# A change to a kernel

A Trainium2 kernel in raw Bass for eight cores. Each change is traced through the code before it is run; then its result is given, and at the end why.

## The inputs

From the reference program:

~~~python
kernel_name = 'mk_adj_resnorm_d1_adj_r2_a68433'
_drawn_inputs = setup_inputs
def setup_inputs(seed: int=0):
    np.random.seed(seed)
    _w = jnp.asarray
    def _rec_inputs():
        import jax
        import jax.numpy as jnp
        _gk = jax.random.key(seed)
        x = 7.22e-05 + 1 * jax.random.normal(jax.random.fold_in(_gk, 1), (3327, 512), jnp.float32)
        _w = (1.0 + jnp.arange(3327, dtype=jnp.float32)) ** (-0.5)
        _w = _w / _w.mean()
        _pij = jnp.clip(0.00480914 * _w[:, None] * _w[None, :], 0.0, 1.0)
        _a = jax.random.uniform(jax.random.fold_in(_gk, 2), (3327, 3327)) < _pij
        adj = _a.astype(jnp.int32)
        return (x, adj)
    x, adj = _rec_inputs()
    def _L0_gnn_setup():
        import jax, jax.numpy as jnp
        import numpy as np
        N, D, O = (4096, 512, 512)
        key = jax.random.key(seed)
        ks = jax.random.split(key, 6)
        s = 1.0 / np.sqrt(D)
        x = jax.random.normal(ks[0], (N, D), dtype=jnp.float32)
        adj = jax.random.randint(ks[1], (N, N), 0, 2, dtype=jnp.int32)
        Wf = jax.random.normal(ks[2], (D, D), dtype=jnp.float32) * s
        Wg = jax.random.normal(ks[3], (D, D), dtype=jnp.float32) * s
        W = jax.random.normal(ks[4], (D, O), dtype=jnp.float32) * s
        bf = jnp.zeros((D,), dtype=jnp.float32)
        bg = jnp.zeros((D,), dtype=jnp.float32)
        bW = jnp.zeros((O,), dtype=jnp.float32)
        return {'x': x, 'adj': adj, 'Wf': Wf, 'bf': bf, 'Wg': Wg, 'bg': bg, 'W': W, 'bW': bW}
    _L0_gnn_all = _L0_gnn_setup()
    _L0_gnn_in = {k: v for k, v in _L0_gnn_all.items() if k in ('Wf', 'bf', 'Wg', 'bg', 'W', 'bW')}
    del _L0_gnn_all
    return {'x': x, 'adj': adj, 'L0_gnn_Wf': _L0_gnn_in['Wf'], 'L0_gnn_bf': _L0_gnn_in['bf'], 'L0_gnn_Wg': _L0_gnn_in['Wg'], 'L0_gnn_bg': _L0_gnn_in['bg'], 'L0_gnn_W': _L0_gnn_in['W'], 'L0_gnn_bW': _L0_gnn_in['bW']}
def setup_inputs(seed=0):
    import zlib
    import numpy as np
    out = dict(_drawn_inputs(seed))
    spreads = {'L0_gnn_bf': (0.0, 0.1), 'L0_gnn_bg': (0.0, 0.46), 'L0_gnn_bW': (0.0, 0.1)}
    factors = {}
    for name, (base, spread) in spreads.items():
        noise = np.random.default_rng([zlib.crc32(name.encode()), seed]).standard_normal(out[name].shape)
        drawn = base * np.exp(spread * noise) if base else spread * noise
        out[name] = jnp.asarray(drawn.astype(out[name].dtype))
    for name, factor in factors.items():
        out[name] = (out[name] * factor).astype(out[name].dtype)
    return out
~~~

## The kernel

This version passes the check below. Parts that the changes do not touch are left out, as marked.

~~~python
from contextlib import ExitStack
import concourse.bass as bass
from concourse import mybir
ALU = mybir.AluOpType
ACT = mybir.ActivationFunctionType
AX = mybir.AxisListType
F32 = mybir.dt.float32
F32R = mybir.dt.float32r
F16 = mybir.dt.float16
BF16 = mybir.dt.bfloat16
I32 = mybir.dt.int32
NCORES = 8
P = 128
EPS = 1e-5
TOP = 14
PSCALE = float(2 ** TOP)
MASKED = float(2.0 ** 126)
PAD_BIAS = -1e30
LEAST_MAX = float(2.0 ** -30)
EXPONENT_BITS = 0x7F800000
HALF_BIAS = float(127 << 22)
SCALE_BITS = float((TOP + 2 * 127) << 23)
def gnn_kernel(nc, fq, xT, x_nat, adjT, x_rows, WgT, W, bW, out):
    KC, _, D = WgT.shape
    NQ = x_rows.shape[0]
    T = 2 * x_nat.shape[0]
    FQ = NQ + D + 2
    assert fq.shape[2] == FQ
    HQ = NQ // 2
    QT = HQ // 2
    ROWS = [min(P, NQ - i * P) for i in range(-(-NQ // P))]
    NR = len(ROWS)
    NPAIR = T // 2
    assert NQ == 4 * QT and NR == 4 and ROWS[-1] < P and T % 2 == 0 and KC * P == D
    SUM_GROWTH = 2.0 ** -12
    assert T * P < 2 ** 12
    XPIECES = [(0, 2), (2, 4), (4, 6), (6, 8), (8, 10), (10, 12), (12, 14), (14, 18), (18, 22), (22, T)]
    XGROUPS = [(0, 2), (2, 4), (4, 6), (6, len(XPIECES))]
    NX, NG = len(XPIECES), len(XGROUPS)
    ACT_PIECES = 8
    GROUP_PAIRS = [XPIECES[b - 1][1] // 2 for _, b in XGROUPS]
    X_JOINS, W_JOIN, NJ = (0, 1, 2, 3), 4, 5
    ADJ_RING, SIGN_RING, V_RING, E_RING, SLOTS = 4, 3, 4, 6, 3
    END_GROUPS = (4, 2, 2)
    END_TILES = sum(END_GROUPS)
    START_TILES = 12
    TAIL_TILES = 4
    WARM_UP = 9
    REST_ORDER = (2, 3, 0, 1)
    DENSE = (0.73105858, -1.37795275)
    HALVES = ((0, HQ), (HQ, NQ))
    FULL = (T - END_TILES) // 2
    units = [(2 * p, 2, 0, NQ) for p in range(FULL)]
    for lo, hi in HALVES:
        units += [(T - sum(END_GROUPS[g:]), n, lo, hi) for g, n in enumerate(END_GROUPS)]
    NU = len(units)
    HALF_UNITS = (NU - FULL) // 2
    LAST_UNIT = (FULL + HALF_UNITS - 1, NU - 1)
    soft = [(a, 2, lo, hi) for lo, hi in HALVES for a in range(0, START_TILES, 2)]
    SPLIT_SOFT = len(soft) // 2
    soft += [(a, 2, 0, NQ) for a in range(START_TILES, T, 2)]
    NS = len(soft)
    V_EARLY = START_TILES // 2 + 2
    with ExitStack() as ctx:
        def sb(name, shape, dt):
            return ctx.enter_context(nc.sbuf_tensor(name, shape, dt))
        def sem(name):
            return ctx.enter_context(nc.semaphore(name))
        with nc.sbuf_tensor("fq_r", [P, 2, KC - 1, NQ + D], F32R) as rounded:
            fq_r = rounded
            with nc.sbuf_tensor("wg_r", [P, 2, KC, D], F32R) as rounded:
                wg_r = rounded
        xs = sb("xs", [P, T, 2, D], F16)
        V = sb("V", [P, T, 2, D], F16)
        xs_late = xs[:, T - 8:T, :, :].rearrange("p t s d -> p (t s d)")
        spare = xs_late.bitcast(F32)
        x_all = V[:, :, :, :].rearrange("p t s d -> p t (s d)").bitcast(F32)
        S = sb("S", [P, T, NQ], F32)
        att = S[:, :, :].rearrange("p t n -> p (t n)").bitcast(F16).rearrange("p (t h s n) -> p t h s n", t=T, h=2, s=2)
        adj_t = sb("adj_t", [P, ADJ_RING, 2, NQ], I32)
        sign = sb("sign", [P, SIGN_RING, 2 * NQ], BF16)
        with nc.sbuf_tensor("f_r", [P, 2, KC, NQ], F32R) as rounded:
            f_r = rounded
        v32 = sb("v32", [P, V_RING, 2, D], F32)
        qs = sb("qs", [P, 2, KC, NQ], F16)
        nb = sb("nb", [P, NQ], F32)
        row = sb("row", [P, NQ], F32)
        W_n = sb("W_n", [P, KC, D], F32)
        ident = sb("ident", [P, P], F32)
        ones = sb("ones", [P, P], F32)
        dense = sb("dense", [P, P // 2, 2], F32)
        S_flat = S[:, :, :].rearrange("p t n -> p (t n)")
        def in_S(start, chunks, width):
            return S_flat[:, start:start + chunks * width].rearrange("p (c n) -> p c n", c=chunks)
        fq_s = in_S(0, KC, FQ)
        xq_s, Wf_s = fq_s[:, :, 0:NQ], fq_s[:, :, NQ:NQ + D]
        bf_c, bg_c = fq_s[:, :, NQ + D], fq_s[:, :, NQ + D + 1]
        WgT_s = in_S(KC * FQ, KC, D)
        f32 = in_S(KC * (FQ + D), KC, NQ)
        fbg = in_S(KC * (FQ + D + NQ), KC, NQ)
        xs_flat = xs[:, :, :, :].rearrange("p t s d -> p (t s d)").bitcast(F32)
        E_SIZE = 2 * NQ
        E = xs_flat[:, 0:E_RING * E_SIZE].rearrange("p (r n) -> p r n", r=E_RING)
        W_AT = E_RING * E_SIZE
        Ws = xs_flat[:, W_AT:W_AT + KC * D].bitcast(F16).rearrange("p (s c d) -> p s c d", s=2, c=KC)
        assert W_AT + KC * D <= 2 * FULL * D
        Y_AT = 2 * FULL * D
        y = xs_flat[:, Y_AT:Y_AT + NR * D].rearrange("p (h d) -> p h d", h=NR)
        bWs = xs_flat[:, Y_AT + NR * D:Y_AT + (NR + 1) * D]
        u_s = qs
        xq_r, Wf_r = fq_r[:, :, :, 0:NQ], fq_r[:, :, :, NQ:NQ + D]
        fq_hi32 = fq_r[:, 0, :, :].bitcast(F32)
        wg_hi32, f_hi32 = (half[:, 0, :, :].bitcast(F32) for half in (wg_r, f_r))
        neg_bg = sb("neg_bg", [P, KC], F32)
        X_STAT = 0
        XQ_STAT, WF_STAT, WG_STAT, W_STAT = (NX + i * KC for i in range(4))
        stats = sb("stats", [P, W_STAT + KC], F32)
        peak = sb("peak", [P, NJ, 5], F32)
        sc = sb("sc", [P, 32], F32)
        floored = sb("floored", [P, 5, 2], F32)
        pad_bias = sb("pad_bias", [P, 1], F32)
        neg_half = sb("neg_half", [P, 1], F32)
        table_loaded = sb("table_loaded", [P, 1], F32)
        top_col = sb("top_col", [P, NQ // QT], F32)
        fin = sb("fin", [P, 5, NR], F32)
        RECIPROCAL, FACTOR, RSTD, VARIANCE, SHIFT = range(5)
        ps = ctx.enter_context(nc.psum_tensor("ps", [P, 8, 512], F32))
        F_BANK, Q_BANK, NB_BANK = 0, 4, 0
        M_BANK = (4, 5)
        U_BANKS, SUM_BANK = (0, 2, 3, 1), 7
        LAST = NR - 1
        SHORT = ROWS[LAST]
        STRIP = D // 2
        assert SHORT == 32
        Y_PARTS = [(0, P, D, 4), (1, P, D, 5), (2, P, D, 6), (LAST, 2 * SHORT, STRIP, 7)]
        top = ps[:, 6:8, 0:NQ]
        total = top
        bn6 = sb("bn6", [P, len(Y_PARTS) + 1, 6], F32)
        bn2 = sb("bn2", [P, NR, 2], F32)
        f_in = [sem(f"f_in{k}") for k in range(KC)]
        wg_in = [sem(f"wg_in{k}") for k in range(KC)]
        w_in, bW_in, y_in = sem("w_in"), sem("bW_in"), sem("y_in")
        x_in = [sem(f"x_in{n}") for n in range(NX)]
        adj_in = [sem(f"adj_in{n}") for n in range(ADJ_RING)]
        v_in = [sem(f"v_in{n}") for n in range(V_RING)]
        ident_zeroed, ident_ready, ones_ready, half_ready, dense_ready = (sem("ident_zeroed"), sem("ident_ready"),
                                                             sem("ones_ready"), sem("half_ready"), sem("dense_ready"))
        fbg_parts = sem("fbg_parts")
        xq_hi, Wf_hi, xq_lo, Wf_lo = sem("xq_hi"), sem("Wf_hi"), sem("xq_lo"), sem("Wf_lo")
        wg_hi, wg_lo, f_hi, f_lo = sem("wg_hi"), sem("wg_lo"), sem("f_hi"), sem("f_lo")
        nbg_ready, fbg_ready, f_done, f_ready = sem("nbg_ready"), sem("fbg_ready"), sem("f_done"), sem("f_ready")
        q_done, q_hi, q_lo, nb_done, nb_ready = sem("q_done"), sem("q_hi"), sem("q_lo"), sem("nb_done"), sem("nb_ready")
        peak_ready, peak_laid, peak_joined = sem("peak_ready"), sem("peak_laid"), sem("peak_joined")
        x_bounds, prep = sem("x_bounds"), sem("prep")
        x_scaled, q_scaled, w_scaled = sem("x_scaled"), sem("q_scaled"), sem("w_scaled")
        v_scale_ready = sem("v_scale_ready")
        xs_scaled, xs_hi, xs_lo = sem("xs_scaled"), sem("xs_hi"), sem("xs_lo")
        v_scaled, v_hi, v_lo_early, v_lo = sem("v_scaled"), sem("v_hi"), sem("v_lo_early"), sem("v_lo")
        scores_done, evacuated, sign_ready, masked = (sem("scores_done"), sem("evacuated"), sem("sign_ready"),
                                                      sem("masked"))
        topped, folded, row_top, turned = sem("topped"), sem("folded"), sem("row_top"), sem("turned")
        col_ready, m_spread = sem("col_ready"), sem("m_spread")
        lowered, exp_done = sem("lowered"), sem("exp_done")
        att_hi, att_lo = sem("att_hi"), sem("att_lo")
        summed, row_total, sum_done, factor_ready = sem("summed"), sem("row_total"), sem("sum_done"), sem("factor_ready")
        W_scaled, W_hi, W_lo, u_done, u_hi, u_lo = (sem("W_scaled"), sem("W_hi"), sem("W_lo"), sem("u_done"),
# ... lines 167 to 175 left out
        mX = (mQ_parts, *mX[1:])
        mXq, mWf, mWg, mBf = range(mQ_parts + 1, mQ_parts + 5)
        out_unit, exponent = (6 + 3 * NG + i for i in range(2))
        def col(k):
            return sc[:, k:k + 1]
        def group_of(pair):
            return len([end for end in GROUP_PAIRS if end <= pair])
        def slot_bank(u):
            return {NU - 2: U_BANKS[3], NU - 1: M_BANK[1]}.get(u, 2 * ((u + 1) % SLOTS))
        def slot_of(u):
            a, n, lo, hi = units[u]
            bank = slot_bank(u)
            banks = -(-n * (hi - lo) // 512) if hi - lo < NQ else n
            flat = ps[:, bank:bank + banks, :].rearrange("p b n -> p (b n)")
            return flat.rearrange("p (t n) -> p t n", n=512 if hi - lo == NQ else 256)[:, 0:n, 0:hi - lo]
        JOIN_PARTS = ([(2, 0, 1), (3, 1, 5)], [(1, 0, 1)], [(slot_bank(3), 0, 1)], [(slot_bank(5), 0, 1)],
                      [(slot_bank(FULL), 0, 1)])
        U_FREE = [max(u for u in range(NU) if slot_bank(u) <= bank < slot_bank(u) + max(units[u][1] // 2, 1)) + 1
                  if bank not in M_BANK else NU for bank in U_BANKS]
        assert U_FREE == [NU - 3, NU - 2, NU - 2, NU - 1]
        def strip(h):
            return slice(h * SHORT, (h + 1) * SHORT), slice(h * STRIP, (h + 1) * STRIP)
        def tiles_of(buf, unit):
            a, n, lo, hi = unit
            return buf[:, a:a + n, lo:hi]
        def ring(buf, k, unit):
            a, n, lo, hi = unit
            return buf[:, k, 0:n * (hi - lo)].rearrange("p (t n) -> p t n", t=n)
        def spread_over(vec, unit):
            a, n, lo, hi = unit
            return vec[:, lo:hi].unsqueeze(1).to_broadcast([P, n, hi - lo])
        def weights(unit, half):
            a, n, lo, hi = unit
            h = slice(lo // HQ, hi // HQ)
            return att[:, a:a + n, h, half, :].rearrange("p t h n -> p (t h) n")
        def halved(ap, unit):
            return ap.rearrange("p t (h n) -> p (t h) n", n=HQ)
        def adj_slot(pair):
            return (pair - NPAIR) % ADJ_RING
        def v_split_of(pair):
            return (v_lo_early, pair + 1) if pair < V_EARLY else (v_lo, pair - V_EARLY + 1)
        def use_of(pair):
            return len([p for p in range(pair + 1) if adj_slot(p) == adj_slot(pair)])
        block = ctx.enter_context(nc.Block())
        @block.sync
        def _(sp):
            for k in range(KC):
                sp.dma_start(fq_s[:, k, :], fq[k, :, :]).then_inc(f_in[k], 16)
            def load_wg(k):
                sp.dma_start(WgT_s[:, k, :], WgT[k, :, :]).then_inc(wg_in[k], 16)
            def load_x(n):
                a, b = XPIECES[n]
                sp.dma_start(x_all[:, a:b, :].rearrange("p (r t) d -> p r (t d)", t=2),
                             xT[a // 2:b // 2, :, :].rearrange("r p d -> p r d")).then_inc(x_in[n], 16)
            def load_adj(pair):
                sp.dma_start(adj_t[:, adj_slot(pair), :, :], adjT[pair, :, :, :]).then_inc(
                    adj_in[adj_slot(pair)], 16)
            def load_v(pair):
                sp.dma_start(v32[:, pair % V_RING, :, :], x_nat[pair, :, :, :]).then_inc(
                    v_in[pair % V_RING], 16)
# ... lines 236 to 248 left out
            def load_next_v(pair):
                sp.wait_ge(*v_split_of(pair - V_RING))
                load_v(pair)
# ... lines 252 to 258 left out
            sp.wait_ge(scores_done, NU)
            for i, n in enumerate(ROWS):
                if i < LAST:
                    sp.dma_start(y[:, i, :], x_rows[i * P:i * P + n, :]).then_inc(y_in, 16)
# ... lines 263 to 266 left out
            for pair in range(2 * V_RING - 1, NPAIR):
                load_next_v(pair)
            for i, n in enumerate(ROWS):
                if i < LAST:
                    sp.wait_ge(out_ready, i + 1)
                    sp.dma_start(out[i * P:i * P + n, :], y[:, i, :]).then_inc(stored, 16)
            part, columns = strip(0)
            sp.wait_ge(last_out_ready, 1)
            sp.dma_start(out[LAST * P:NQ, columns], y[part, LAST, 0:STRIP]).then_inc(stored, 16)
            sp.wait_ge(stored, 16 * (NR + 1))
        @block.gpsimd
        def _(pool):
            nc.gpsimd.memset(ident[:, :], 0.0).then_inc(ident_zeroed, 1)
            pool.wait_ge(ident_zeroed, 1)
            nc.gpsimd.affine_select(out=ident[:, :], in_=ident[:, :], compare_op=ALU.not_equal, fill=1.0, base=0,
                                    pattern=[[-1, P]], channel_multiplier=1).then_inc(ident_ready, 1)
            nc.gpsimd.memset(neg_half[:, :], -0.5).then_inc(half_ready, 1)
            for k in range(1, KC):
                pool.wait_ge(Wf_hi, k)
                nc.gpsimd.tensor_tensor(Wf_r[:, 1, k - 1, :], Wf_s[:, k, :], fq_hi32[:, k - 1, NQ:NQ + D],
                                        ALU.subtract).then_inc(Wf_lo, 1)
            for k in range(KC):
                pool.wait_ge(wg_hi, k + 1)
                nc.gpsimd.tensor_tensor(wg_r[:, 1, k, :], WgT_s[:, k, :], wg_hi32[:, k, :],
                                        ALU.subtract).then_inc(wg_lo, 1)
            pool.wait_ge(f_hi, KC)
            for i, m in enumerate(REST_ORDER):
                pool.wait_ge(f_ready, i + 1)
                nc.gpsimd.tensor_tensor(f_r[:, 1, m, :], f32[:, m, :], f_hi32[:, m, :],
                                        ALU.subtract).then_inc(f_lo, 1)
            pool.wait_ge(fbg_parts, KC)
            nc.gpsimd.tensor_tensor(fbg[:, 0:2, :], fbg[:, 0:2, :], fbg[:, 2:4, :], ALU.add).then_inc(fbg_parts, 1)
            for pair in range(NPAIR):
                pool.wait_ge(xs_hi, pair + 1)
                tiles = slice(2 * pair, 2 * pair + 2)
                nc.gpsimd.tensor_tensor(xs[:, tiles, 1, :], x_all[:, tiles, :], xs[:, tiles, 0, :],
                                        ALU.subtract).then_inc(xs_lo, 1)
                if pair == 0:
                    pool.wait_ge(fbg_parts, KC + 1)
                    nc.gpsimd.tensor_tensor(fbg[:, 0, :], fbg[:, 0, :], fbg[:, 1, :], ALU.add).then_inc(fbg_ready, 1)
            for pair in range(V_EARLY):
                pool.wait_ge(v_hi, pair + 1)
                tiles = slice(2 * pair, 2 * pair + 2)
                nc.gpsimd.tensor_tensor(V[:, tiles, 1, :], v32[:, pair % V_RING, :, :], V[:, tiles, 0, :],
                                        ALU.subtract).then_inc(v_lo_early, 1)
            pool.wait_ge(y_in, 16 * (NR + 1))
            pool.wait_ge(bW_in, 16)
            for i in range(LAST):
                nc.gpsimd.tensor_tensor(y[:, i, :], y[:, i, :], bWs, ALU.add).then_inc(y_biased, 1)
            for h in range(2):
                part, columns = strip(h)
                pool.wait_ge(y_biased, LAST + h)
                nc.gpsimd.tensor_tensor(y[part, LAST, 0:STRIP], y[part, LAST, 0:STRIP], bWs[part, columns],
                                        ALU.add).then_inc(y_biased, 1)
            pool.wait_ge(y_biased, NR + 1)
            pool.wait_ge(W_hi, 1)
            for c in range(KC):
                nc.gpsimd.tensor_tensor(Ws[:, 1, c, :], W_n[:, c, :], Ws[:, 0, c, :], ALU.subtract).then_inc(W_lo, 1)
            pool.wait_ge(half_ready, 1)
            for i, n, _, _ in Y_PARTS:
                pool.wait_ge(variance_ready, i + 1)
                nc.gpsimd.tensor_tensor(fin[0:n, RSTD, i:i + 1], fin[0:n, VARIANCE, i:i + 1], neg_half[0:n, :],
                                        ALU.pow).then_inc(rstd_ready, 1)
        @block.scalar
        def _(act):
            act.wait_ge(half_ready, 1)
            nc.scalar.activation(table_loaded[:, :], neg_half[:, :], ACT.Exp)
            def x_split(pair):
                act.wait_ge(x_scaled, group_of(pair) + 1)
                tiles = slice(2 * pair, 2 * pair + 2)
                nc.scalar.activation(x_all[:, tiles, :], x_all[:, tiles, :], ACT.Copy,
                                     scale=col(sX[group_of(pair)])).then_inc(xs_scaled, 1)
                act.wait_ge(xs_scaled, pair + 1)
                nc.scalar.copy(xs[:, tiles, 0, :], x_all[:, tiles, :]).then_inc(xs_hi, 1)
            def x_bound(n):
                a, b = XPIECES[n]
                act.wait_ge(x_in[n], 16)
                first = (a - XPIECES[ACT_PIECES][0]) * D
                nc.scalar.activation(spare[:, first:first + (b - a) * D], x_all[:, a:b, :].rearrange("p t d -> p (t d)"),
                                     ACT.Square, accum_out=stats[:, X_STAT + n:X_STAT + n + 1]).then_inc(x_bounds, 1)
            def v_split(pair):
                act.wait_ge(v_scale_ready, 1)
                act.wait_ge(v_in[pair % V_RING], 16 * (pair // V_RING + 1))
                act.wait_ge(xs_lo, pair + 1)
                hi, x = V[:, 2 * pair:2 * pair + 2, 0, :], v32[:, pair % V_RING, :, :]
                if pair < V_EARLY:
                    nc.scalar.activation(x, x, ACT.Copy, scale=col(sV)).then_inc(v_scaled, 1)
                    act.wait_ge(v_scaled, pair + 1)
                    nc.scalar.copy(hi, x).then_inc(v_hi, 1)
                else:
                    nc.scalar.activation(hi, x, ACT.Copy, scale=col(sV)).then_inc(v_hi, 1)
            minus_half = neg_half[:, :]
            def edge_sign(u):
                unit = units[u]
                a, n, lo, hi = unit
                for pair in range(a // 2, (a + n) // 2):
                    act.wait_ge(adj_in[adj_slot(pair)], 16 * use_of(pair))
                if u >= SIGN_RING:
                    act.wait_ge(masked, u - SIGN_RING + 1)
                slot = adj_slot(a // 2)
                src = adj_t[:, slot:slot + n // 2, :, lo:hi].rearrange("p r t n -> p (r t) n")
                nc.scalar.activation(ring(sign, u % SIGN_RING, unit), src, ACT.Sign, bias=minus_half).then_inc(sign_ready, 1)
            def soften(n):
                unit = soft[n]
# ... lines 371 to 373 left out
                    act.wait_ge(att_lo, n - E_RING + 1)
                    act.wait_ge(summed, n - E_RING + 1)
                e, s = ring(E, n % E_RING, unit), tiles_of(S, unit)
                if a + tiles < T:
                    last = nc.scalar.activation(e, s, ACT.Exp)
                else:
                    nc.scalar.activation(e[:, 0:tiles - 1, :], s[:, 0:tiles - 1, :], ACT.Exp)
                    last = nc.scalar.activation(e[:, tiles - 1, :], s[:, tiles - 1, :], ACT.Exp, bias=pad_bias[:, :])
                last.then_inc(exp_done, 1)
                act.wait_ge(exp_done, n + 1)
                nc.scalar.activation(weights(unit, 0), halved(e, unit), ACT.Copy, scale=PSCALE).then_inc(att_hi, 1)
            for k in range(1, KC):
                act.wait_ge(f_in[k], 16)
                nc.scalar.copy(xq_r[:, 0, k - 1, :], xq_s[:, k, :]).then_inc(xq_hi, 1)
                nc.scalar.copy(Wf_r[:, 0, k - 1, :], Wf_s[:, k, :]).then_inc(Wf_hi, 1)
            for k in range(KC):
                act.wait_ge(wg_in[k], 16)
                nc.scalar.copy(wg_r[:, 0, k, :], WgT_s[:, k, :]).then_inc(wg_hi, 1)
            act.wait_ge(f_in[0], 16)
            nc.scalar.activation(neg_bg[:, :], bg_c, ACT.Copy, scale=-1.0).then_inc(nbg_ready, 1)
            for m in range(KC):
                act.wait_ge(f_done, m + 1)
                nc.scalar.activation(f_r[:, 0, m, :], ps[:, F_BANK + m, 0:NQ], ACT.Identity,
                                     bias=bf_c[:, m:m + 1]).then_inc(f_hi, 1)
            for m in REST_ORDER:
                nc.scalar.activation(f32[:, m, :], ps[:, F_BANK + m, 0:NQ], ACT.Identity,
                                     bias=bf_c[:, m:m + 1]).then_inc(f_ready, 1)
            act.wait_ge(nbg_ready, 1)
            for i, k in enumerate(REST_ORDER):
                act.wait_ge(f_ready, i + 1)
                nc.scalar.activation(fbg[:, k, :], f32[:, k, :], ACT.Copy, scale=neg_bg[:, k:k + 1]).then_inc(fbg_parts, 1)
            x_split(0)
            x_split(1)
            act.wait_ge(q_scaled, 1)
            for m in range(KC):
                act.wait_ge(q_done, m + 1)
                nc.scalar.activation(qs[:, 0, m, :], ps[:, Q_BANK + m, 0:NQ], ACT.Copy, scale=col(sQ)).then_inc(q_hi, 1)
            act.wait_ge(nb_done, 1)
            nc.scalar.copy(nb[:, :], ps[:, NB_BANK, 0:NQ]).then_inc(nb_ready, 1)
            edge_sign(0)
            x_split(2)
            x_split(3)
            edge_sign(1)
            x_bound(ACT_PIECES)
            x_split(4)
            edge_sign(2)
# ... lines 420 to 465 left out
            act.wait_ge(w_scaled, 1)
            nc.scalar.activation(W_n[:, :, :], W_n[:, :, :], ACT.Copy, scale=col(sW)).then_inc(W_scaled, 1)
            act.wait_ge(W_scaled, 1)
            nc.scalar.copy(Ws[:, 0, :, :], W_n[:, :, :]).then_inc(W_hi, 1)
            for c in range(KC):
                act.wait_ge(u_done, c + 1)
                nc.scalar.activation(u_s[:, 0, c, :], ps[:, U_BANKS[c], 0:NQ], ACT.Copy,
                                     scale=SUM_GROWTH / PSCALE).then_inc(u_hi, 1)
            for i in range(LAST):
                act.wait_ge(shift_ready, i + 1)
                nc.scalar.activation(y[:, i, :], y[:, i, :], ACT.Identity, bias=fin[:, SHIFT, i:i + 1],
                                     scale=fin[:, RSTD, i:i + 1]).then_inc(out_ready, 1)
            part, columns = strip(1)
            act.wait_ge(last_out_ready, 1)
            act.dma_start(out[LAST * P:NQ, columns], y[part, LAST, 0:STRIP]).then_inc(stored, 16)
        @block.vector
        def _(dve):
            links = [0]
            def link(ins):
                links[0] += 1
                ins.then_inc(prep, 1)
                dve.wait_ge(prep, links[0])
            def amax(dst, src):
                return nc.vector.tensor_reduce(dst, src, AX.X if len(src.shape) == 2 else AX.XY, ALU.max,
                                               apply_absolute_value=True)
            def stat(k):
                return stats[:, k:k + 1]
            def scale_of(dst, maximum, n=1):
                bounds = sc[:, maximum:maximum + n]
                exponents = sc[:, exponent:exponent + n].bitcast(I32)
                link(nc.vector.tensor_scalar(exponents, bounds.bitcast(I32), EXPONENT_BITS, None, ALU.bitwise_and))
                return nc.vector.tensor_scalar(sc[:, dst:dst + n].bitcast(I32), exponents, -1.0, SCALE_BITS, ALU.mult,
                                               ALU.add)
            def take_peak(n, dst):
                dve.wait_ge(peak_laid, n + 1)
                for bank, a, b in JOIN_PARTS[n]:
                    laid = ps[:, bank, 0:(b - a) * P].rearrange("p (w k) -> p w k", k=P)
                    link(nc.vector.tensor_reduce(floored[:, a:b, 0], laid, AX.X, ALU.max))
                nc.vector.tensor_reduce(sc[:, dst:dst + b], floored[:, 0:b, :], AX.X, ALU.max).then_inc(peak_joined, 1)
                dve.wait_ge(peak_joined, n + 1)
            def x_max(n):
                a, b = XPIECES[n]
                dve.wait_ge(x_in[n], 16)
                return amax(stat(X_STAT + n), x_all[:, a:b, :])
            def v_low(pair):
                dve.wait_ge(v_hi, pair + 1)
                tiles = slice(2 * pair, 2 * pair + 2)
                nc.vector.scalar_tensor_tensor(V[:, tiles, 1, :], v32[:, pair % V_RING, :, :], col(sV),
                                               V[:, tiles, 0, :], ALU.mult, ALU.subtract).then_inc(v_lo, 1)
            def q_low(m):
                dve.wait_ge(q_hi, m + 1)
                nc.vector.scalar_tensor_tensor(qs[:, 1, m, :], ps[:, Q_BANK + m, 0:NQ], col(sQ), qs[:, 0, m, :],
                                               ALU.mult, ALU.subtract).then_inc(q_lo, 1)
            def unscale(dst, s, t):
                link(nc.vector.tensor_scalar(col(dst), col(s), col(t), None, ALU.mult))
                link(nc.vector.reciprocal(col(dst), col(dst)))
            def x_peak(g):
                a, b = XGROUPS[g]
                if b == NX:
                    dve.wait_ge(x_bounds, NX - ACT_PIECES)
                    bound = stat(X_STAT + ACT_PIECES)
                    whole = bound.bitcast(I32)
                    link(nc.vector.tensor_reduce(bound, stats[:, X_STAT + ACT_PIECES:X_STAT + NX], AX.X, ALU.max))
                    link(nc.vector.tensor_scalar(whole, whole, 1, None, ALU.logical_shift_right))
                    link(nc.vector.tensor_scalar(whole, whole, HALF_BIAS, None, ALU.add))
                    b = ACT_PIECES + 1
                nc.vector.tensor_reduce(peak[:, X_JOINS[g], 0:1], stats[:, X_STAT + a:X_STAT + b], AX.X,
                                        ALU.max).then_inc(peak_ready, 1)
            def x_group(g):
                take_peak(X_JOINS[g], mX[g])
                scale_of(sX[g], mX[g]).then_inc(x_scaled, 1)
                dve.wait_ge(x_scaled, g + 1)
            def wg_max(k):
                dve.wait_ge(wg_in[k], 16)
                return amax(stat(WG_STAT + k), WgT_s[:, k, :])
            for i, value in enumerate(DENSE):
                nc.vector.memset(dense[:, :, i], value).then_inc(dense_ready, 1)
            nc.vector.memset(ones[:, :], 1.0).then_inc(ones_ready, 1)
            link(nc.vector.memset(floored[:, :, 1], LEAST_MAX))
            dve.wait_ge(ident_ready, 1)
            nc.vector.tensor_scalar(pad_bias[:, :], ident[:, P - 1:P], PAD_BIAS, None, ALU.mult)
            for k in range(KC):
                dve.wait_ge(f_in[k], 16)
                if k:
                    dve.wait_ge(xq_hi, k)
                    nc.vector.tensor_tensor(xq_r[:, 1, k - 1, :], xq_s[:, k, :], fq_hi32[:, k - 1, 0:NQ],
                                            ALU.subtract).then_inc(xq_lo, 1)
                amax(stat(XQ_STAT + k), xq_s[:, k, :])
                amax(stat(WF_STAT + k), Wf_s[:, k, :])
            link(nc.vector.tensor_reduce(peak[:, 0, 4:5], bf_c, AX.X, ALU.max, apply_absolute_value=True))
            for k in range(KC - 1):
                wg_max(k)
            link(wg_max(KC - 1))
            link(nc.vector.tensor_reduce(peak[:, 0, 1:4], stats[:, XQ_STAT:W_STAT].rearrange("p (g c) -> p g c", c=KC),
                                         AX.X, ALU.max))
            x_max(0)
            link(x_max(1))
            x_peak(0)
            x_group(0)
            link(nc.vector.tensor_scalar(col(mF), col(mXq), col(mWf), float(D), ALU.mult, ALU.mult))
            link(nc.vector.tensor_scalar(col(mF), col(mF), col(mBf), None, ALU.add))
            link(nc.vector.tensor_scalar(col(mQ), col(mF), col(mWg), float(D), ALU.mult, ALU.mult))
            scale_of(sQ, mQ).then_inc(q_scaled, 1)
            dve.wait_ge(q_scaled, 1)
            x_max(2)
            link(x_max(3))
            x_peak(1)
            x_max(4)
            for m in range(KC):
                q_low(m)
            x_group(1)
            unscale(kX[0], sQ, sX[0])
# ... lines 578 to 580 left out
            def evacuate(u):
                unit = units[u]
                dve.wait_ge(scores_done, u + 1)
                nc.vector.scalar_tensor_tensor(slot_of(u), slot_of(u), col(kX[group_of(unit[0] // 2)]),
                                               spread_over(nb, unit), ALU.mult, ALU.max).then_inc(evacuated, 1)
            def mask(u):
                unit = units[u]
                dve.wait_ge(evacuated, u + 1)
                dve.wait_ge(sign_ready, u + 1)
                nc.vector.scalar_tensor_tensor(tiles_of(S, unit), ring(sign, u % SIGN_RING, unit), MASKED, slot_of(u),
                                               ALU.mult, ALU.min).then_inc(masked, 1)
            tops = [0]
            def raise_top(u):
                a, n, lo, hi = units[u]
                dve.wait_ge(masked, u + 1)
                for b in range(a, a + n, 2):
                    if u == 0:
                        nc.vector.tensor_copy(top[:, :, lo:hi], S[:, b:b + 2, lo:hi]).then_inc(topped, 1)
                    else:
                        dve.wait_ge(topped, tops[0])
                        nc.vector.tensor_tensor(top[:, :, lo:hi], S[:, b:b + 2, lo:hi], top[:, :, lo:hi],
                                                ALU.max).then_inc(topped, 1)
                    tops[0] += 1
            def fold_max(h):
                raise_top(LAST_UNIT[h])
                lo, hi = HALVES[h]
                dve.wait_ge(topped, tops[0])
                nc.vector.tensor_reduce(row[:, lo:hi], top[:, :, lo:hi].rearrange("p r n -> p n r"), AX.X,
                                        ALU.max).then_inc(row_top, 1)
            def max_column(h):
                dve.wait_ge(turned, h + 1)
                nc.vector.tensor_reduce(top_col[0:QT, 2 * h:2 * h + 2],
                                        ps[0:QT, M_BANK[h], 0:2 * P].rearrange("p (h n) -> p h n", h=2), AX.X,
                                        ALU.max).then_inc(col_ready, 1)
            def lower(n):
                unit = soft[n]
                a, tiles, lo, hi = unit
                dve.wait_ge(m_spread, 1 if hi == HQ else 2)
                h = slice(lo // HQ, hi // HQ)
                m = ps[:, M_BANK[0]:M_BANK[1] + 1, 0:HQ][:, h, :].unsqueeze(1)
                s = tiles_of(S, unit).rearrange("p t (h n) -> p t h n", n=HQ)
                nc.vector.tensor_tensor(s, s, m.to_broadcast([P, tiles, (hi - lo) // HQ, HQ]),
                                        ALU.subtract).then_inc(lowered, 1)
            def weights_low(n):
                unit = soft[n]
                dve.wait_ge(att_hi, n + 1)
                nc.vector.scalar_tensor_tensor(weights(unit, 1), halved(ring(E, n % E_RING, unit), unit), PSCALE,
                                               weights(unit, 0), ALU.mult, ALU.subtract).then_inc(att_lo, 1)
            def add_total(n):
                unit = soft[n]
                a, _, lo, hi = unit
                e = ring(E, n % E_RING, unit)
                dve.wait_ge(exp_done, n + 1)
                if a == 0:
                    nc.vector.tensor_copy(total[:, :, lo:hi], e).then_inc(summed, 1)
                else:
                    dve.wait_ge(summed, n)
                    nc.vector.tensor_tensor(total[:, :, lo:hi], e, total[:, :, lo:hi], ALU.add).then_inc(summed, 1)
            def w_max(c):
                dve.wait_ge(w_in, 16)
                return amax(stat(W_STAT + c), W_n[:, c, :])
# ... lines 642 to 730 left out
            dve.wait_ge(summed, NS)
            nc.vector.tensor_reduce(row[:, :], total.rearrange("p r n -> p n r"), AX.X, ALU.add).then_inc(row_total, 1)
            def u_low(c):
                dve.wait_ge(u_hi, c + 1)
                nc.vector.scalar_tensor_tensor(u_s[:, 1, c, :], ps[:, U_BANKS[c], 0:NQ], SUM_GROWTH / PSCALE,
                                               u_s[:, 0, c, :], ALU.mult, ALU.subtract).then_inc(u_lo, 1)
            u_low(0)
            u_low(1)
            dve.wait_ge(sum_done, 1)
            for n, a, b in ((P, 0, NR - 1), (ROWS[-1], NR - 1, NR)):
# ... lines 741 to 743 left out
                nc.vector.tensor_scalar(fin[0:n, FACTOR, a:b], fin[0:n, RECIPROCAL, a:b], sc[0:n, out_unit:out_unit + 1],
                                        None, ALU.mult).then_inc(factor_ready, 1)
            for c in range(2, KC):
                u_low(c)
# ... lines 748 to 752 left out
            def residual(i):
                _, n, width, bank = Y_PARTS[i]
                dve.wait_ge(y_done, i + 1)
                nc.vector.scalar_tensor_tensor(y[0:n, i, 0:width], ps[0:n, bank, 0:width], fin[0:n, FACTOR, i:i + 1],
                                               y[0:n, i, 0:width], ALU.mult, ALU.add).then_inc(y_ready, 1)
            def row_stats(i):
                _, n, width, _ = Y_PARTS[i]
                dve.wait_ge(y_ready, i + 1)
                nc.vector.bn_stats(bn6[0:n, i, :], y[0:n, i, 0:width]).then_inc(bn_done, 1)
            def join_strips():
                for h in range(2):
                    dve.wait_ge(bn_done, NR)
                    nc.vector.tensor_copy(bn6[strip(h)[0], NR, :], bn6[strip(1 - h)[0], LAST, :]).then_inc(strips_joined, 1)
            def aggregate(i):
                _, n, width, _ = Y_PARTS[i]
                dve.wait_ge(bn_done, i + 1)
                if i == LAST:
                    dve.wait_ge(strips_joined, 2)
                nc.vector.bn_aggr(bn2[0:n, i, :], bn6[0:n, i:i + D // width, :]).then_inc(mean_ready, 1)
            def variance(i):
                dve.wait_ge(mean_ready, i + 1)
                n = Y_PARTS[i][1]
                nc.vector.tensor_scalar(fin[0:n, VARIANCE, i:i + 1], bn2[0:n, i, 1:2], EPS, None,
                                        ALU.add).then_inc(variance_ready, 1)
            def shift(i):
                dve.wait_ge(rstd_ready, i + 1)
                nc.vector.tensor_scalar(fin[:, SHIFT, i:i + 1], bn2[:, i, 0:1], fin[:, RSTD, i:i + 1], -1.0,
                                        ALU.mult, ALU.mult).then_inc(shift_ready, 1)
            for i in range(LAST):
                residual(i)
# ... lines 783 to 795 left out
            nc.vector.tensor_scalar(y[0:n, LAST, 0:STRIP], y[0:n, LAST, 0:STRIP], bn2[0:n, LAST, 0:1],
                                    fin[0:n, RSTD, LAST:NR], ALU.subtract, ALU.mult).then_inc(last_out_ready, 1)
        @block.tensor
        def _(pe):
            rows = dense[:, :, :].rearrange("p a b -> p (a b)")
            pe.wait_ge(dense_ready, len(DENSE))
            for _ in range(WARM_UP):
                nc.tensor.matmul(ps[:, Q_BANK, 0:P], rows, rows, start=True, stop=True)
            pe.wait_ge(f_in[0], 16)
            for m in range(KC):
                nc.tensor.matmul(ps[:, F_BANK + m, 0:NQ], Wf_s[:, 0, m * P:(m + 1) * P], xq_s[:, 0, :], start=True,
                                 stop=False)
            def f_product(m, k, w_half, x_half, stop=False):
                return nc.tensor.matmul(ps[:, F_BANK + m, 0:NQ], Wf_r[:, w_half, k - 1, m * P:(m + 1) * P],
                                        xq_r[:, x_half, k - 1, :], start=False, stop=stop)
            for k in range(1, KC):
# ... lines 812 to 820 left out
                for m in range(KC):
                    if k < KC - 1:
                        f_product(m, k, 1, 0)
                    else:
                        f_product(m, k, 0, 1)
                        f_product(m, k, 1, 0, stop=True).then_inc(f_done, 1)
            def lay_peak(n):
                pe.wait_ge(peak_ready, n + 1)
                for bank, a, b in JOIN_PARTS[n]:
                    for w in range(a, b):
                        last = nc.tensor.transpose(ps[:, bank, (w - a) * P:(w - a + 1) * P],
                                                   peak[:, n, w:w + 1].to_broadcast([P, P]), ident[:, :])
                last.then_inc(peak_laid, 1)
            def q_product(m, k, w_half, f_half, start=False, stop=False):
                return nc.tensor.matmul(ps[:, Q_BANK + m, 0:NQ], wg_r[:, w_half, k, m * P:(m + 1) * P],
                                        f_r[:, f_half, k, :], start=start, stop=stop)
            pe.wait_ge(ident_ready, 1)
            for k in range(KC):
                pe.wait_ge(wg_hi, k + 1)
                pe.wait_ge(f_hi, k + 1)
                for m in range(KC):
                    q_product(m, k, 0, 0, start=(k == 0))
                if k == 2:
                    pe.wait_ge(f_ready, 2)
                    lay_peak(X_JOINS[0])
                pe.wait_ge(wg_lo, k + 1)
                for m in range(KC):
                    q_product(m, k, 1, 0)
            for i, k in enumerate(REST_ORDER[:2]):
                pe.wait_ge(f_lo, i + 1)
                for m in range(KC):
                    q_product(m, k, 0, 1)
            pe.wait_ge(f_lo, KC)
            for m in range(KC):
                q_product(m, REST_ORDER[2], 0, 1)
                q_product(m, REST_ORDER[3], 0, 1, stop=True).then_inc(q_done, 1)
            pe.wait_ge(f_ready, KC)
            lay_peak(X_JOINS[1])
            def scores(u, first=0, last_tile=None):
                a, n, lo, hi = units[u]
                last_tile = n if last_tile is None else last_tile
                dst = slot_of(u)
                if first == 0:
                    pe.wait_ge(xs_lo, (a + n) // 2)
                    if u >= SLOTS:
                        pe.wait_ge(masked, u - SLOTS + 1)
                for j in range(first, last_tile):
                    for k in range(KC):
                        x_hi, x_lo = (xs[:, a + j, s, k * P:(k + 1) * P] for s in range(2))
                        q_high, q_rest = (qs[:, s, k, lo:hi] for s in range(2))
                        if u == 0 and j == 0:
                            pe.wait_ge(q_hi, k + 1)
                        nc.tensor.matmul(dst[:, j, :], x_hi, q_high, start=(k == 0), stop=False)
                        nc.tensor.matmul(dst[:, j, :], x_lo, q_high, start=False, stop=False)
                        if u == 0 and j == 0:
                            pe.wait_ge(q_lo, k + 1)
                        last = nc.tensor.matmul(dst[:, j, :], x_hi, q_rest, start=False, stop=(k == KC - 1))
                if last_tile == n:
                    last.then_inc(scores_done, 1)
            def turn_max(h):
                pe.wait_ge(row_top, h + 1)
                for g in range(2):
                    start = HALVES[h][0] + g * QT
                    last = nc.tensor.transpose(ps[0:QT, M_BANK[h], g * P:(g + 1) * P], row[:, start:start + QT], ident[:, :])
                last.then_inc(turned, 1)
            def spread_max(h):
                pe.wait_ge(col_ready, h + 1)
                for g in range(2):
                    k = 2 * h + g
                    last = nc.tensor.transpose(ps[:, M_BANK[h], g * QT:(g + 1) * QT],
                                               top_col[0:QT, k:k + 1].to_broadcast([QT, P]), ident[0:QT, 0:QT])
                last.then_inc(m_spread, 1)
# ... lines 893 to 906 left out
            for u in range(NU):
                if u == 0:
                    pe.wait_ge(peak_joined, X_JOINS[0] + 1)
                    scores(u, 0, 1)
                    pe.wait_ge(ones_ready, 1)
                    pe.wait_ge(fbg_ready, 1)
                    nc.tensor.matmul(ps[:, NB_BANK, 0:NQ], ones[:, :], fbg[:, 0, :], start=True,
                                     stop=True).then_inc(nb_done, 1)
                    scores(u, 1)
                elif u == 1:
# ... lines 917 to 919 left out
                elif u == 2:
                    pe.wait_ge(nb_ready, 1)
                    pe.wait_ge(peak_joined, X_JOINS[1] + 1)
                    scores(u)
                elif u == 3:
                    pe.wait_ge(peak_joined, X_JOINS[2] + 1)
                    scores(u)
                    pe.wait_ge(masked, 5 - SLOTS + 1)
                    lay_peak(X_JOINS[3])
                elif u == 5:
                    pe.wait_ge(peak_joined, X_JOINS[3] + 1)
                    scores(u)
                elif u == FULL - 1:
# ... lines 933 to 936 left out
                elif u == FULL:
                    pe.wait_ge(peak_joined, W_JOIN + 1)
                    scores(u)
                elif u == LAST_UNIT[0] + 1:
# ... lines 941 to 955 left out
            FIRST_FULL = 2 * SPLIT_SOFT - START_TILES // 2
# ... lines 957 to 983 left out
def build_program(nc, shapes, out_shape):
    args = [nc.dram_tensor(name, shape, I32 if name == "adjT" else F32, kind="ExternalInput").ap()
            for name, shape in shapes]
    out = nc.dram_tensor("out", out_shape, F32, kind="ExternalOutput").ap()
    gnn_kernel(nc, *args, out)
# ... lines 989 to 1002 left out
    def pairs(blocks):
        return blocks.reshape(tiles // 2, 2, P, -1).transpose(0, 2, 1, 3)
# ... lines 1005 to 1024 left out
~~~

## The check

Each version is built for the chip and then run in the instruction-level simulator with its race detector on. The run must end, and the outputs must be finite and agree with the reference within bounds. A version can fail by a data race, a semaphore race, a deadlock, NaN or inf, wrong values, a read of memory that it has not written, or a refusal by the build. The simulator fills memory that was never written with NaN and refuses most reads of bytes that still belong to an earlier tile.

## Change 1, to the kernel above

~~~diff
--- before.py
+++ after.py
@@ -46,7 +46,6 @@
     START_TILES = 12
     TAIL_TILES = 4
     WARM_UP = 9
-    REST_ORDER = (2, 3, 0, 1)
     DENSE = (0.73105858, -1.37795275)
     HALVES = ((0, HQ), (HQ, NQ))
     FULL = (T - END_TILES) // 2
@@ -96,8 +95,7 @@
         xq_s, Wf_s = fq_s[:, :, 0:NQ], fq_s[:, :, NQ:NQ + D]
         bf_c, bg_c = fq_s[:, :, NQ + D], fq_s[:, :, NQ + D + 1]
         WgT_s = in_S(KC * FQ, KC, D)
-        f32 = in_S(KC * (FQ + D), KC, NQ)
-        fbg = in_S(KC * (FQ + D + NQ), KC, NQ)
+        fbg = in_S(KC * (FQ + D), KC, NQ)
         xs_flat = xs[:, :, :, :].rearrange("p t s d -> p (t s d)").bitcast(F32)
         E_SIZE = 2 * NQ
         E = xs_flat[:, 0:E_RING * E_SIZE].rearrange("p (r n) -> p r n", r=E_RING)
@@ -112,6 +110,7 @@
         fq_hi32 = fq_r[:, 0, :, :].bitcast(F32)
         wg_hi32, f_hi32 = (half[:, 0, :, :].bitcast(F32) for half in (wg_r, f_r))
         neg_bg = sb("neg_bg", [P, KC], F32)
+        bf_bg = sb("bf_bg", [P, KC], F32)
         X_STAT = 0
         XQ_STAT, WF_STAT, WG_STAT, W_STAT = (NX + i * KC for i in range(4))
         stats = sb("stats", [P, W_STAT + KC], F32)
@@ -148,7 +147,8 @@
         fbg_parts = sem("fbg_parts")
         xq_hi, Wf_hi, xq_lo, Wf_lo = sem("xq_hi"), sem("Wf_hi"), sem("xq_lo"), sem("Wf_lo")
         wg_hi, wg_lo, f_hi, f_lo = sem("wg_hi"), sem("wg_lo"), sem("f_hi"), sem("f_lo")
-        nbg_ready, fbg_ready, f_done, f_ready = sem("nbg_ready"), sem("fbg_ready"), sem("f_done"), sem("f_ready")
+        nbg_ready, bf_bg_ready, fbg_ready, f_done = (sem("nbg_ready"), sem("bf_bg_ready"), sem("fbg_ready"),
+                                                     sem("f_done"))
         q_done, q_hi, q_lo, nb_done, nb_ready = sem("q_done"), sem("q_hi"), sem("q_lo"), sem("nb_done"), sem("nb_ready")
         peak_ready, peak_laid, peak_joined = sem("peak_ready"), sem("peak_laid"), sem("peak_joined")
         x_bounds, prep = sem("x_bounds"), sem("prep")
@@ -188,7 +188,7 @@
             banks = -(-n * (hi - lo) // 512) if hi - lo < NQ else n
             flat = ps[:, bank:bank + banks, :].rearrange("p b n -> p (b n)")
             return flat.rearrange("p (t n) -> p t n", n=512 if hi - lo == NQ else 256)[:, 0:n, 0:hi - lo]
-        JOIN_PARTS = ([(2, 0, 1), (3, 1, 5)], [(1, 0, 1)], [(slot_bank(3), 0, 1)], [(slot_bank(5), 0, 1)],
+        JOIN_PARTS = ([(0, 0, 1), (1, 1, 5)], [(1, 0, 1)], [(slot_bank(3), 0, 1)], [(slot_bank(5), 0, 1)],
                       [(slot_bank(FULL), 0, 1)])
         U_FREE = [max(u for u in range(NU) if slot_bank(u) <= bank < slot_bank(u) + max(units[u][1] // 2, 1)) + 1
                   if bank not in M_BANK else NU for bank in U_BANKS]
@@ -286,14 +286,13 @@
                 nc.gpsimd.tensor_tensor(Wf_r[:, 1, k - 1, :], Wf_s[:, k, :], fq_hi32[:, k - 1, NQ:NQ + D],
                                         ALU.subtract).then_inc(Wf_lo, 1)
             for k in range(KC):
+                pool.wait_ge(f_in[k], 16)
+            pool.wait_ge(nbg_ready, 1)
+            nc.gpsimd.tensor_tensor(bf_bg[:, :], bf_c, neg_bg[:, :], ALU.mult).then_inc(bf_bg_ready, 1)
+            for k in range(KC):
                 pool.wait_ge(wg_hi, k + 1)
                 nc.gpsimd.tensor_tensor(wg_r[:, 1, k, :], WgT_s[:, k, :], wg_hi32[:, k, :],
                                         ALU.subtract).then_inc(wg_lo, 1)
-            pool.wait_ge(f_hi, KC)
-            for i, m in enumerate(REST_ORDER):
-                pool.wait_ge(f_ready, i + 1)
-                nc.gpsimd.tensor_tensor(f_r[:, 1, m, :], f32[:, m, :], f_hi32[:, m, :],
-                                        ALU.subtract).then_inc(f_lo, 1)
             pool.wait_ge(fbg_parts, KC)
             nc.gpsimd.tensor_tensor(fbg[:, 0:2, :], fbg[:, 0:2, :], fbg[:, 2:4, :], ALU.add).then_inc(fbg_parts, 1)
             for pair in range(NPAIR):
@@ -386,22 +385,19 @@
                 act.wait_ge(f_in[k], 16)
                 nc.scalar.copy(xq_r[:, 0, k - 1, :], xq_s[:, k, :]).then_inc(xq_hi, 1)
                 nc.scalar.copy(Wf_r[:, 0, k - 1, :], Wf_s[:, k, :]).then_inc(Wf_hi, 1)
+            act.wait_ge(f_in[0], 16)
+            nc.scalar.activation(neg_bg[:, :], bg_c, ACT.Copy, scale=-1.0).then_inc(nbg_ready, 1)
             for k in range(KC):
                 act.wait_ge(wg_in[k], 16)
                 nc.scalar.copy(wg_r[:, 0, k, :], WgT_s[:, k, :]).then_inc(wg_hi, 1)
-            act.wait_ge(f_in[0], 16)
-            nc.scalar.activation(neg_bg[:, :], bg_c, ACT.Copy, scale=-1.0).then_inc(nbg_ready, 1)
             for m in range(KC):
                 act.wait_ge(f_done, m + 1)
                 nc.scalar.activation(f_r[:, 0, m, :], ps[:, F_BANK + m, 0:NQ], ACT.Identity,
                                      bias=bf_c[:, m:m + 1]).then_inc(f_hi, 1)
-            for m in REST_ORDER:
-                nc.scalar.activation(f32[:, m, :], ps[:, F_BANK + m, 0:NQ], ACT.Identity,
-                                     bias=bf_c[:, m:m + 1]).then_inc(f_ready, 1)
-            act.wait_ge(nbg_ready, 1)
-            for i, k in enumerate(REST_ORDER):
-                act.wait_ge(f_ready, i + 1)
-                nc.scalar.activation(fbg[:, k, :], f32[:, k, :], ACT.Copy, scale=neg_bg[:, k:k + 1]).then_inc(fbg_parts, 1)
+            act.wait_ge(bf_bg_ready, 1)
+            for m in range(KC):
+                nc.scalar.activation(fbg[:, m, :], ps[:, F_BANK + m, 0:NQ], ACT.Identity, bias=bf_bg[:, m:m + 1],
+                                     scale=neg_bg[:, m:m + 1]).then_inc(fbg_parts, 1)
             x_split(0)
             x_split(1)
             act.wait_ge(q_scaled, 1)
@@ -559,6 +555,10 @@
             link(nc.vector.tensor_reduce(peak[:, 0, 1:4], stats[:, XQ_STAT:W_STAT].rearrange("p (g c) -> p g c", c=KC),
                                          AX.X, ALU.max))
             x_max(0)
+            for m in range(KC):
+                dve.wait_ge(f_hi, m + 1)
+                nc.vector.scalar_tensor_tensor(f_r[:, 1, m, :], ps[:, F_BANK + m, 0:NQ], bf_c[:, m:m + 1],
+                                               f_hi32[:, m, :], ALU.add, ALU.subtract).then_inc(f_lo, 1)
             link(x_max(1))
             x_peak(0)
             x_group(0)
@@ -841,20 +841,22 @@
                 for m in range(KC):
                     q_product(m, k, 0, 0, start=(k == 0))
                 if k == 2:
-                    pe.wait_ge(f_ready, 2)
+                    pe.wait_ge(f_lo, 2)
+                    pe.wait_ge(fbg_parts, 2)
                     lay_peak(X_JOINS[0])
                 pe.wait_ge(wg_lo, k + 1)
                 for m in range(KC):
                     q_product(m, k, 1, 0)
-            for i, k in enumerate(REST_ORDER[:2]):
-                pe.wait_ge(f_lo, i + 1)
+            for k in range(KC - 2):
+                pe.wait_ge(f_lo, k + 1)
                 for m in range(KC):
                     q_product(m, k, 0, 1)
             pe.wait_ge(f_lo, KC)
             for m in range(KC):
-                q_product(m, REST_ORDER[2], 0, 1)
-                q_product(m, REST_ORDER[3], 0, 1, stop=True).then_inc(q_done, 1)
-            pe.wait_ge(f_ready, KC)
+                q_product(m, KC - 2, 0, 1)
+                q_product(m, KC - 1, 0, 1, stop=True).then_inc(q_done, 1)
+            pe.wait_ge(fbg_parts, KC)
+            pe.wait_ge(peak_joined, X_JOINS[0] + 1)
             lay_peak(X_JOINS[1])
             def scores(u, first=0, last_tile=None):
                 a, n, lo, hi = units[u]
~~~

### Trace

1. The hunks in order.
   - `REST_ORDER` goes.
   - `f32` leaves S; `fbg` moves to its offset.
   - `bf_bg` [128,4] is added.
   - Semaphore `f_ready` goes; `bf_bg_ready` comes.
   - `JOIN_PARTS[0]` moves from banks 2 and 3 to 0 and 1.
   - Pool gains the `bf_bg` product and loses the `f_lo` subtractions.
   - ACT computes `neg_bg` before the `wg_hi` copies, and `fbg` straight from banks 0-3.
   - DVE writes `f_r[:, 1, m, :]` from banks 0-3.
   - PE waits on `f_lo`, `fbg_parts` and `peak_joined` in place of `f_ready`.

2. Sizes: NQ=416, D=512, KC=4, T=26, FQ=930. S holds 10816 floats per partition. WgT_s ends at 4·(930+512)=5768, so `fbg` now covers 5768 to 7432, which is S tiles 13 to 17; it used to cover 7432 to 9096. Can a mask overwrite it too early? `mask(6)` is the first to touch tile 13. The only late reader is the matmul with `fbg[:, 0, :]`, which increments `nb_done`. ACT copies `nb` after `act.wait_ge(nb_done, 1)`, and PE issues scores(2) only after `pe.wait_ge(nb_ready, 1)`. `mask(6)` needs scores(6), so it comes after that read.

3. Space: `bf_bg` adds 16 bytes. The large tensors (xs 53248, V 53248, S 43264, adj_t 13312, sign 4992, v32 16384, qs 6656, nb and row 3328, W_n 8192, and 1536 for ident, ones and dense) sum to 204160, and the small ones add under 1 KiB. The usable space, about 208 KiB with the default DMA scratch, is more than 5 KiB away.

4. The `bf_bg` operands. Pool reads `bf_c`, a column in each chunk of `fq_s`, after waits on all four `f_in[k]`, and `neg_bg` after `pool.wait_ge(nbg_ready, 1)`. All are in SBUF, so Pool may read them. ACT writes `neg_bg` after f_in[1..3] in its loop and then `f_in[0]`, so every chunk of `bg_c` has landed. ACT later uses `neg_bg` as scale, and its own wait on `nbg_ready` is gone. Is that same-engine read still ordered? `act.wait_ge(bf_bg_ready, 1)` follows a Pool instruction that itself waited for `nbg_ready`; the chain closes it.

5. Value: Identity gives ps·(-bg) + bf·(-bg) = -bg·(ps+bf), which is the old f32·neg_bg. The low half is (ps+bf) - f_hi, the same quantity the removed Pool subtraction formed. Scale and bias as [P,1] pointers both appear on the passing `y` activation.

6. The DVE instruction has one PSUM input (`ps`), a [P,1] SBUF scalar (`bf_c[:, m:m+1]`), SBUF `f_hi32`, and F32R output. The Trainium skill allows one PSUM tensor input for VectorE. `dve.wait_ge(f_hi, m + 1)` orders both the bank, already finished by `f_done`, and the high half. f_r shares bytes with v32, which is loaded later; the start of the first v loads is in left-out lines. PE reads of f_r end with `q_done`, and DVE's accesses come before them through `f_lo`.

7. Does inserting four instructions before `link(x_max(1))` break `x_peak(0)`? It reads the stats of pieces 0 and 1. `x_max(0)` is still earlier on the same engine than the linked `x_max(1)`, and DVE is a strict FIFO whose next operation, by the skill's drain account, follows the earlier pipeline flush; the link then waits for the completion of the later instruction.

8. PE at k=2: `f_lo`≥2 and `fbg_parts`≥2 mean that DVE and ACT have both finished banks 0 and 1. `lay_peak(0)` then writes bank 0 columns 0 to 128 and bank 1 columns 0 to 512. The loop `(w - a) * P` for w=1..4 gives 0, 128, 256 and 384: exactly a bank. `take_peak(0)` reads those shapes, and its last b is 5 as before.

9. `lay_peak(1)` writes bank 1 again. The added `pe.wait_ge(peak_joined, X_JOINS[0] + 1)` means ≥1. `take_peak` links every reduction of the banks before the instruction that increments `peak_joined`, so the old contents are consumed.

10. Bank reuse afterwards. scores(0) writes slot 2, banks 2 and 3; `f_lo`≥4 and `fbg_parts`≥4 precede it on PE, so both readers are done. The nb matmul writes bank 0 after `peak_joined`≥1. scores(2) takes banks 0 and 1 after `nb_ready` and `peak_joined`≥2.

11. `fbg_parts` counts: ACT gives 1 to 4; Pool adds the fifth after waiting for 4. PE's thresholds 2 and 4 can only be met by ACT's ordered increments. `f_lo` has DVE as its one producer, in order 0 to 3, matching `range(KC - 2)` (k=0, 1) and then ≥4 for k=2 and 3. `q_product` still covers every k for the low half, with `stop` on k=3.

12. Is there a cycle? PE at k=2 needs `peak_ready`, hence DVE: `wg_in`, x_in[0], all `f_hi`, x_in[1]. `f_hi` needs `f_done`, issued earlier on PE. It also needs `fbg_parts` 2, hence `bf_bg_ready`, hence Pool after `Wf_hi` and `nbg_ready`, both before any ACT wait on PE results. `wg_lo` is behind `bf_bg` on Pool, which needs nothing from PE. `lay_peak(1)` needs `take_peak(0)`, which needs only `peak_laid` 1. x_split(0) on ACT comes after fbg, and `fbg_parts` does not depend on it. No cycle in the printed lines; the DMA order in left-out lines stays unseen.

13. The xs overlay: fq_r takes bytes 0 to 22272 of xs and wg_r 22272 to 38656. x_split(0) and x_split(1) write bytes 0 to 8192 after `x_scaled`≥1, which follows `peak_laid`, after all `f_product` matmuls. From x_split(2) on, `q_done` has been waited for. The new DVE instruction reads f_r only, not fq_r.

14. The remaining suspicion: ACT's `fbg` read of bank m and DVE's low-half read of bank m. ACT begins fbg 0 after f_hi 4 and `bf_bg_ready`; DVE begins low 0 after f_hi 1 and x_max(0). Nothing orders them within one bank. They are two reads and cannot change a value in a memory-race sense, but the skill warns that on the chip ScalarE read with VectorE read on one bank and quadrant raises a collision. Whether the simulator's detector counts read against read is not shown by any printed line. Each later write to these banks waits for both readers, by steps 8 and 10, so no race involving a write is left.

15. Weighing: values, bytes, counts and waits all close. The riskiest new access is `lay_peak(0)` writing banks 0 and 1 over f; `pe.wait_ge(f_lo, 2)` with `pe.wait_ge(fbg_parts, 2)` closes it. The unordered pair of reads in step 14 is the one opening, and would show as a bank conflict if counted. A pass is the likelier forecast.

Verdict before the run: it passes the check (chance of passing: 71 in 100).

### Result

The version failed with a data race.

~~~text
PsumBankConflict: PSUM bank conflict (core 0): Activation READ(ps) and the earlier DVE READ(ps) both use PSUM bank 0, partitions 0-31, and nothing orders them: the earlier instruction is DVE instruction #24 and engine Activation is only synchronized with DVE instructions through #14.
Prior Instruction I-611 : DVE TensorScalarPtr wait:S[f_hi]>=1 out=[dt.float32r@f_r_set+1664:[[3328, 128], [1, 416]]] in=[dt.float32@ps_set:[[4096, 128], [1, 416]], dt.float32@S_set+928:[[10816, 128], [930, 1]], dt.float32@f_r_set:[[3328, 128], [1, 416]]] op0=AluOpType.add reverse0=False op1=AluOpType.subtract reverse1=False apply_transpose=False is_tensor_scalar_addr=False is_scalar_tensor_tensor=True is_tensor_tensor_scan=False negate_second_output=False  update:S[f_lo]++1
Current Instruction I-261 : ACT Activation wait:S[bf_bg_ready]>=1 out=[dt.float32@S_set+5768:[[10816, 128], [1, 416]]] in=[dt.float32@ps_set:[[4096, 128], [1, 416]], dt.float32@bf_bg_set:[[4, 128], [1, 1]], dt.float32@neg_bg_set:[[4, 128], [1, 1]], 0] func=ActivationFunctionType.Identity  update:S[fbg_parts]++1
~~~

## Trying a fix

Step 14 found it: Activation I-261, the first `fbg` read, and DVE I-611, the low-half read, share `ps` bank 0. I-261 waits only for `bf_bg_ready`, which leaves DVE instruction #24 uncovered. Each `fbg` read, in all four banks, needs `f_lo` to reach `m + 1`.

~~~diff
--- before.py
+++ after.py
@@ -397,4 +397,5 @@
             act.wait_ge(bf_bg_ready, 1)
             for m in range(KC):
+                act.wait_ge(f_lo, m + 1)
                 nc.scalar.activation(fbg[:, m, :], ps[:, F_BANK + m, 0:NQ], ACT.Identity, bias=bf_bg[:, m:m + 1],
                                      scale=neg_bg[:, m:m + 1]).then_inc(fbg_parts, 1)
~~~

DVE alone raises `f_lo`, in bank order, so each `fbg` read now follows the DVE read of its bank. DVE reaches those reads through loads and `f_hi`, which ACT issues before its new waits, so the printed lines form no cycle. Counts and space stay unchanged. The remaining risk is a second fault that the conflict hid, in the reused banks 0 and 1 or in a left-out line; the printed waits cover those banks. Chance of passing: 88 in 100.

The patched version passed the check.

The pass confirms that `act.wait_ge(f_lo, m + 1)` cures the conflict in the check; the patched version was not run on a chip. Each `fbg` read gives up its overlap with the low-half read of the same bank, and now also stands behind `x_max(0)` and its load. Making DVE wait on `fbg_parts` before each low half is the other place. The forecast's "through loads and `f_hi`" leaves out `xq_hi` and `ident_ready`, neither of which needs `fbg`.

## Why change 1 failed

The deciding rule comes from the Trainium skill's PSUM page: two engines on one bank and quadrant at once collide, "reads against reads included". Before the change ACT alone read f from PSUM, and Pool formed the low half from `f32` in SBUF, so no second reader existed.

A chip would be harmed if the two reads overlapped: the page measured ScalarE read against VectorE read raising the error, with mostly wrong data for colliding readers.

The trace in hindsight. Step 14 left open whether the detector counts read against read. The check's text does not say, but the page that the step cited includes reads, so that page and the printed waits showed the hazard before the run. Step 15 was false where it wrote that "values, bytes, counts and waits all close", and where it called `lay_peak(0)` the riskiest new access: that write is ordered, and the pair of reads was not.

Step 7 leaned on the drain for visibility, which the VectorE page denies. What serves `x_peak(0)` there is the link on the later `x_max(1)`: DVE is strict FIFO, and the page says that one intervening DVE operation removed the stale read. The patched version passed with that order unchanged.

To carry over. When a change moves a PSUM read to a second engine, list every engine that touches that bank and quadrant and see that waits, direct or through a chain, order each pair of accesses by different engines, reads against reads included.
